# A change to a kernel

A Trainium2 kernel in raw Bass. Each change is traced through the code before it is run; then its result is given, and at the end why.

## The inputs

The reference program's inputs, by name, type and shape:

~~~text
x: float32 [64, 128, 128]
adj: float32 [128, 128]
L0_gnn_W: float32 [128, 128]
L0_gnn_b_lin: float32 [128]
L0_gnn_b: float32 [128]
L0_ffn_Wg: float32 [8, 128]
L0_ffn_bg: float32 [8]
L0_ffn_W1: float32 [8, 512, 128]
L0_ffn_b1: float32 [8, 512]
L0_ffn_W2: float32 [8, 128, 512]
L0_ffn_b2: float32 [8, 128]
L1_gnn_Wg0: float32 [128, 128]
L1_gnn_bg0: float32 [128]
L1_gnn_Wg1: float32 [128, 128]
L1_gnn_bg1: float32 [128]
L1_gnn_Wih: float32 [4, 512, 128]
L1_gnn_Whh: float32 [4, 512, 128]
L1_gnn_bih: float32 [4, 512]
L1_gnn_bhh: float32 [4, 512]
L1_ffn_router_w: float32 [8, 128]
L1_ffn_w1: float32 [8, 128, 128]
L1_ffn_b1: float32 [8, 128]
L1_ffn_w2: float32 [8, 128, 128]
L1_ffn_b2: float32 [8, 128]
L2_gnn_W_lin: float32 [128, 128]
L2_gnn_W_val: float32 [128, 128]
L2_gnn_a: float32 [4, 32]
L2_gnn_W_out: float32 [128, 128]
L2_gnn_src: int32 [256]
L2_gnn_dst: int32 [256]
L2_ffn_gate_w: float32 [128, 16]
L2_ffn_gate_b: float32 [16]
L2_ffn_w1: float32 [16, 128, 256]
L2_ffn_b1: float32 [16, 256]
L2_ffn_w2: float32 [16, 256, 128]
L2_ffn_b2: float32 [16, 128]
L2_ffn_gamma: float32 [128]
L2_ffn_beta: float32 [128]
L3_gnn_W: float32 [3, 128, 128]
L3_gnn_bias: float32 [128]
L3_ffn_gate_w: float32 [128, 8]
L3_ffn_gate_b: float32 [8]
L3_ffn_W1: float32 [8, 128, 256]
L3_ffn_b1: float32 [8, 256]
L3_ffn_W2: float32 [8, 256, 128]
L3_ffn_b2: float32 [8, 128]
~~~

## The kernel

This version passes the check below. Parts that the changes do not touch are left out, as marked.

~~~python
from contextlib import ExitStack
import concourse.bass as bass
from concourse import mybir
P = 128
NB = 64
GB = 4
NG = NB // GB
COLS = GB * P
EPS = 1e-5
HALF = P // 2
ALU = mybir.AluOpType
ACT = mybir.ActivationFunctionType
# ... lines 13 to 20 left out
        self.n, self.odd, self.least = n, odd, least
# ... lines 22 to 33 left out
def over_groups(engine, group, count=NG):
    first, end = group_number(0), group_number(count - 1)
    group(first, None, first.next())
# ... lines 37 to 42 left out
def over_groups_wide(engine, group, count=NG, head=2, tail=2):
# ... lines 44 to 54 left out
def over_groups_ahead(engine, group, reach, count=NG):
# ... lines 56 to 86 left out
    def sem(self, name):
        s = self.ctx.enter_context(self.nc.semaphore(f"{self.tag}_{name}"))
        self.sems.append(s)
        return s
# ... lines 91 to 101 left out
def split_experts(nc, tag, chip, keep, raw_count, K, turned):
# ... lines 103 to 105 left out
    with Phase(nc, tag) as ph:
        turn = [ph.bank(f"turn{i}") for i in range(4)]
# ... lines 108 to 112 left out
        def source(c):
            return turn[c % 4][:, :] if turned else raw[:, c * COLS:(c + 1) * COLS]
        @block.tensor
        def _(pe):
            if turned:
                pe.wait_ge(chip.raw_loaded, raw_count)
                for c in range(CHUNKS):
# ... lines 120 to 122 left out
                    for b in range(GB):
                        mm = pe.transpose(tile_of(turn[c % 4], b), tile_of(raw[:, c * COLS:(c + 1) * COLS], b),
# ... lines 125 to 127 left out
        def _(scalar):
            scalar.wait_ge(chip.raw_loaded, raw_count)
            for c in range(CHUNKS):
                if turned:
                    scalar.wait_ge(w_turned, c + 1)
                scalar.activation(high[:, c * COLS:(c + 1) * COLS], source(c), ACT.Copy).then_inc(w_high, 1)
# ... lines 134 to 142 left out
def mixture(nc, tag, chip, split, tables, E, HT, act, weighting, residual):
    K = E * HT
    NH = 8
    SCALE, HALVES, DOWN = 1, 2, 5
    S_OUT, S_BACK, S_ADD, S_FINISH = DOWN, DOWN + 1, DOWN + 2, DOWN + 4
    if K > 8:
        S_BACK, S_ADD, S_FINISH = DOWN + 2, DOWN + 4, DOWN + 8
    U = K // 8
    if K < 32:
        LEAD = 2
        S_STATS, S_AGGREGATE, S_NORMAL = 0, U, 3 * U + U // 2
        S_TURN, S_TAKE, S_LOW, S_GATE, S_LOGITS, S_TOP, S_EXPERTS = U, 2 * U, 3 * U, 4 * U, 5 * U, 6 * U, 7 * U
        S_ROUTE, S_EXP, S_WEIGHTS, S_TAKE_WEIGHTS = (0, 2 * U, 3 * U, 4 * U, 4 * U + U // 2), U, 7 * U - 1, 8 * U - 1
    else:
        LEAD = 1
        S_STATS, S_AGGREGATE, S_NORMAL = 3, 5, 20
        S_TURN, S_TAKE, S_LOW, S_GATE, S_LOGITS, S_TOP, S_EXPERTS = 0, 1, 2, 4, 6, 7, 8
        S_ROUTE, S_EXP, S_WEIGHTS, S_TAKE_WEIGHTS = (10, 14, 16, 17, 18), 12, 24, 27
    POOLED = (1, 3, 5, 7)
    NS = 4
    THIRDS = 3 * E if 3 * E <= 32 else 96
    full = weighting != "pair"
    A_END = 2 + full
    B_END = A_END + 2
    C_END = B_END + 2
    D_END = C_END + 4 * (weighting == "renormed")
    STEPS = D_END + 7
    b1 = tables["b1"]
    layernorm = residual == "layernorm"
    x = chip.x
    def lows(k, pooled):
        mine = [i for i in range(NH) if (i in POOLED) == pooled]
        return k // NH * len(mine) + sum(i < k % NH for i in mine)
    def is_pooled(k):
        return k % NH in POOLED
    high, low = split
    held = NG if LEAD == 2 else 2
    xt_low_guard = nc.sbuf_tensor(f"{tag}_xt_low", [P, held * COLS], F32R, side="right")
    xt_low = xt_low_guard.__enter__()
    def turned(buf, g):
        return group_of(buf, g) if LEAD == 2 else buf[:, g.odd * COLS:(g.odd + 1) * COLS]
    with Phase(nc, tag) as ph:
        sb, bank, sem = ph.sb, ph.bank, ph.sem
        norm = Norm(ph, chip)
        xn = norm.xn
        xt_high = sb("xt_high", [P, held * COLS], F32R)
        xt = sb("xt", [P, COLS])
        selector = sb("selector", [3 * E, E * P], BF16)
        b2s = [sb(f"b2_{n}", [3 * E, P], BF16) for n in range(3)]
        logits = sb("logits", [P, GB, E])
        top = sb("top", [P, GB, 8])
        top_at = sb("top_at", [P, GB, 8], U32)
        top_atf = sb("top_atf", [P, GB, 2])
        shifted = sb("shifted", [P, GB, 2])
        pair = sb("pair", [P, GB, 2])
        if full:
            all_shifted = sb("all_shifted", [P, GB, E])
            all_exp = sb("all_exp", [P, GB, E])
        total = sb("total", [P, GB])
        inverse = sb("inverse", [P, GB])
        hot = sb("hot", [P, GB, 2, E])
        thirds = sb("thirds", [P, GB, THIRDS], BF16)
        scratches = [sb(f"scratch{i}", [P, 1]) for i in range(4)]
        own_weights = [sb(f"own_weights{i}", [3 * E, COLS], BF16) for i in range(2)]
        hid = [sb(f"hid{i}", [P, COLS]) for i in range(NS)]
        scaled = [sb(f"scaled{i}", [P, COLS]) for i in range(NS)]
        hid_high = [sb(f"hid_high{i}", [P, COLS], F32R) for i in range(NH)]
        hid_low = [sb(f"hid_low{i}", [P, COLS], F32R) for i in range(NH)]
        out_t = sb("out_t", [P, COLS])
        b2_left = out_t[0:3 * E, 0:P]
        if layernorm:
            normed = out_t
            mix_stats = sb("mix_stats", [P, GB, 6])
            mix_moments = sb("mix_moments", [P, GB, 2])
            mix_var = sb("mix_var", [P, GB])
            mix_rstd = sb("mix_rstd", [P, GB])
        up = [bank(f"up{i}") for i in range(UPS)]
        spread = [bank(f"spread{i}") for i in range(2)]
        down = [bank(f"down{i}") for i in range(2)]
        turn = bank("turn")
# ... lines 223 to 228 stand in the diff
        top_ready = sem("top_ready")
        top_at_ready = sem("top_at_ready")
        step = sem("step")
        exp_ready = sem("exp_ready")
        thirds_clear = sem("thirds_clear")
        thirds_turned = sem("thirds_turned")
        weights_ready = sem("weights_ready")
        selector_step = sem("selector_step")
        b2_step = sem("b2_step")
        up_ready = sem("up_ready")
        hid_ready = sem("hid_ready")
        scaled_ready = sem("scaled_ready")
        high_ready = sem("high_ready")
        low_ready = {False: sem("low_ready"), True: sem("low_ready_pool")}
        down_ready = sem("down_ready")
        spread_ready = sem("spread_ready")
        out_ready = sem("out_ready")
        back_ready = sem("back_ready")
        added = sem("added")
        if layernorm:
            mix_step = sem("mix_step")
            mix_rstd_step = sem("mix_rstd_step")
            mix_out = sem("mix_out")
        def wait_low(engine, g, k):
            p = is_pooled(k)
            engine.wait_ge(low_ready[p], g * lows(K, p) + (lows(k, p) + 1))
        def tiles(engine, stages, extra, prepare):
            def group(g, ahead):
                for k in range(K):
                    for stage, lag in stages:
                        if k >= lag:
                            stage(g, k - lag)
                        elif g.least:
                            stage(g.last(), K + k - lag)
                    if g.least:
                        extra(g.last(), k)
                    prepare(ahead, k)
            over_groups_ahead(engine, group, 3)
            end = group_number(NG - 1)
            for k in range(K):
                for stage, lag in stages:
                    if k < lag:
                        stage(end, K + k - lag)
                extra(end, k)
        block = nc.Block()
        block.__enter__()
        @block.tensor
        def _(pe):
            def turn_tokens(h):
                pe.wait_ge(norm.xn_ready, h + 1)
                if h.least:
                    pe.wait_ge(xt_ready, h.n)
                for b in range(GB):
                    mm = pe.transpose(tile_of(turn, b), tile_of(xn[h.odd], b), chip.ident)
                mm.then_inc(turn_ready, 1)
            def gate_products(h, weights_before):
                pe.wait_ge(xt_ready, h + 1)
                if weights_before is not None:
                    pe.wait_ge(weights_ready, weights_before)
                for b in range(GB):
                    mm = pe.matmul(small[:, b * E:(b + 1) * E], tile_of(xt, b), tables["gates"], start=True, stop=True)
                mm.then_inc(gate_ready, 1)
            def turn_weights(h, logits_before):
                pe.wait_ge(step, h * STEPS + STEPS)
                pe.wait_ge(logits_ready, logits_before)
                for b in range(GB):
                    mm = pe.transpose(tile_of(small[0:THIRDS, :].bitcast(BF16), b), thirds[:, b, :], chip.ident_bf[:, :])
                mm.then_inc(thirds_turned, 1)
            def prepare(ahead, k):
                one, lead = ahead(1), ahead(LEAD)
                if lead and k == S_TURN:
                    turn_tokens(lead)
                if lead and k == S_GATE:
                    gate_products(lead, lead - (LEAD - 1))
                if one and k == S_WEIGHTS:
                    turn_weights(one, one + LEAD if lead else NG)
            def first_product(g, k):
                if k >= UPS or g.least:
# ... lines 307 to 318 stand in the diff
                        pe.wait_ge(scaled_ready, (g * E + (e - 1)) * HT)
                    pe.matmul(spread[e % 2][:, :], selector[:, e * P:(e + 1) * P], own_weights[g.odd][:, :],
                              start=True, stop=True).then_inc(spread_ready, 1)
            def second_product(g, k):
                bank = down[g.odd][:, :]
                if k == 0:
                    if g.least >= 2:
                        pe.wait_ge(added, g - 1)
                    for n in range(3):
                        pe.matmul(bank, b2s[n][:, :], own_weights[g.odd][:, :], start=(n == 0), stop=False)
                    if residual != "plain":
                        pe.matmul(bank, chip.ident_r, turned(xt_high, g), start=False, stop=False)
                        pe.matmul(bank, chip.ident_r, turned(xt_low, g), start=False, stop=False)
                wait_low(pe, g, k)
                w = slice((K + k) * P, (K + k + 1) * P)
                n = k % NH
                pe.matmul(bank, high[:, w], hid_high[n][:, :], start=False, stop=False)
                pe.matmul(bank, high[:, w], hid_low[n][:, :], start=False, stop=False)
                pe.matmul(bank, low[:, w], hid_high[n][:, :], start=False, stop=(k == K - 1))\
                    .then_inc(down_ready, 1)
            def turn_back(g, k):
                if k == S_BACK:
                    pe.wait_ge(out_ready, g + 1)
# ... lines 342 to 350 stand in the diff
            if LEAD == 2:
                turn_tokens(second)
# ... lines 353 to 371 stand in the diff
                    scalar.activation(all_exp[:, :, :], all_shifted[:, :, :], ACT.Exp)
                scalar.activation(pair[:, :, :], shifted[:, :, :], ACT.Exp).then_inc(exp_ready, 1)
            def take_weights(h):
                scalar.wait_ge(thirds_turned, h + 1)
                if h.least >= 2:
                    scalar.wait_ge(spread_ready, (h - 1) * E)
                    scalar.wait_ge(down_ready, (h - 2) * K + 1)
                scalar.activation(own_weights[h.odd][:, :], small[0:3 * E, :].bitcast(BF16)[:, 0:COLS], ACT.Copy)\
                    .then_inc(weights_ready, 1)
            def prepare(ahead, k):
                one, lead = ahead(1), ahead(LEAD)
# ... lines 383 to 389 stand in the diff
                scalar.wait_ge(scaled_ready, g * K + (k + 1))
                if k >= NH or g.least:
                    scalar.wait_ge(down_ready, g * K + (k - NH + 1))
                scalar.activation(hid_high[k % NH][:, :], scaled[k % NS][:, :], ACT.Copy).then_inc(high_ready, 1)
            def activate(g, k):
                scalar.wait_ge(up_ready, g * K + (k + 1))
                if k >= NS or g.least:
                    scalar.wait_ge(scaled_ready, g * K + (k - NS + 1))
                scalar.activation(hid[k % NS][:, :], up[k % UPS][:, :], act, bias=b1[:, k:k + 1])\
                    .then_inc(hid_ready, 1)
            def take_out(g, k):
                if k == S_OUT:
                    scalar.wait_ge(down_ready, g * K + K)
                    if g.least:
                        scalar.wait_ge(back_ready, g.n)
                        if layernorm:
# ... lines 406 to 416 stand in the diff
        def _(dve):
            def split_b2():
                dve.tensor_copy(b2_left, tables["b2"]).then_inc(b2_step, 1)
                dve.wait_ge(b2_step, 1)
                for n in range(3):
                    dve.tensor_copy(b2s[n][:, :], b2_left).then_inc(b2_step, 1)
                    dve.wait_ge(b2_step, 2 * n + 2)
                    if n < 2:
                        dve.tensor_tensor(b2_left, b2_left, b2s[n][:, :], ALU.subtract).then_inc(b2_step, 1)
                        dve.wait_ge(b2_step, 2 * n + 3)
            def normalise(h):
# ... lines 428 to 433 stand in the diff
                    dve.wait_ge(step, (h - 1) * STEPS + A_END)
                dve.tensor_tensor(logits[:, :, :], small[:, 0:GB * E].rearrange("p (b e) -> p b e", b=GB),
                                  tables["gate_bias"].unsqueeze(1).to_broadcast([P, GB, E]), ALU.add)\
                    .then_inc(logits_ready, 1)
            def largest(h):
                wait_apart(dve, logits_ready, h + 1, scratches[0])
                for b in range(GB):
                    op = dve.max(top[:, b, :], logits[:, b, :])
                op.then_inc(top_ready, 1)
            def experts_of(h):
                wait_apart(dve, top_ready, h + 1, scratches[1])
                for b in range(GB):
                    op = dve.max_index(top_at[:, b, :], top[:, b, :], logits[:, b, :])
                op.then_inc(top_at_ready, 1)
            def over_pair(ap):
                return ap.unsqueeze(2).to_broadcast([P, GB, 2])
            def route(h, part):
                at = [{0: 0, 1: A_END, 2: B_END, 3: C_END, 4: D_END}[part]]
                def then(op):
                    op.then_inc(step, 1)
                    at[0] += 1
                def wait_steps():
                    dve.wait_ge(step, h * STEPS + at[0])
                if part == 0:
                    dve.wait_ge(top_at_ready, h + 1)
                    if h.least:
                        dve.wait_ge(step, h * STEPS)
                    then(dve.tensor_copy(top_atf[:, :, :], top_at[:, :, 0:2]))
                    if h.least:
                        dve.wait_ge(exp_ready, h.n)
                    if full:
                        then(dve.tensor_tensor(all_shifted[:, :, :], logits[:, :, :],
                                               top[:, :, 0:1].to_broadcast([P, GB, E]), ALU.subtract))
                    then(dve.tensor_tensor(shifted[:, :, :], top[:, :, 0:2],
                                           top[:, :, 0:1].to_broadcast([P, GB, 2]), ALU.subtract))
                if part == 1:
                    dve.wait_ge(exp_ready, h + 1)
                    then(dve.reduce_sum(total[:, :], (all_exp if full else pair)[:, :, :], AX.X))
                    wait_steps()
                    then(dve.reciprocal(inverse[:, :], total[:, :]))
                if part == 2:
                    wait_steps()
                    then(dve.tensor_tensor(pair[:, :, :], pair[:, :, :], over_pair(inverse[:, :]), ALU.mult))
                    then(dve.tensor_tensor(hot[:, :, :, :],
                                           chip.numbers[:, 0:E].unsqueeze(1).unsqueeze(1).to_broadcast([P, GB, 2, E]),
                                           top_atf[:, :, :].unsqueeze(3).to_broadcast([P, GB, 2, E]), ALU.is_equal))
                if part == 3 and weighting == "renormed":
                    wait_steps()
                    then(dve.reduce_sum(total[:, :], pair[:, :, :], AX.X))
                    wait_steps()
                    then(dve.tensor_scalar(total[:, :], total[:, :], 1e-12, None, ALU.max))
                    wait_steps()
                    then(dve.reciprocal(inverse[:, :], total[:, :]))
                    wait_steps()
                    then(dve.tensor_tensor(pair[:, :, :], pair[:, :, :], over_pair(inverse[:, :]), ALU.mult))
                if part == 4:
                    wait_steps()
                    then(dve.tensor_tensor(hot[:, :, :, :], hot[:, :, :, :],
                                           pair[:, :, :].unsqueeze(3).to_broadcast([P, GB, 2, E]), ALU.mult))
                    wait_steps()
                    left = hot[:, :, 0, :]
                    then(dve.tensor_tensor(left, left, hot[:, :, 1, :], ALU.add))
                    if h.least:
                        dve.wait_ge(thirds_turned, h.n)
                    for n in range(3):
                        third = thirds[:, :, n * E:(n + 1) * E]
                        wait_steps()
                        then(dve.tensor_copy(third, left))
                        if n < 2:
                            wait_steps()
                            then(dve.tensor_tensor(left, left, third, ALU.subtract))
            def prepare(ahead, k):
                one, lead, three = ahead(1), ahead(LEAD), ahead(3)
                if three and k == S_STATS:
                    norm.statistics(dve, three)
                if three and k == S_AGGREGATE:
                    norm.aggregate(dve, three)
                if three and k == S_NORMAL:
                    normalise(three)
# ... lines 513 to 518 stand in the diff
                    largest(lead)
                if lead and k == S_EXPERTS:
                    experts_of(lead)
            def scale(g, k):
                dve.wait_ge(hid_ready, g * K + (k + 1))
                if k % HT == 0:
                    dve.wait_ge(spread_ready, g * E + (k // HT + 1))
                if k >= NS or g.least:
                    wait_low(dve, g, k - NS)
                dve.tensor_tensor(scaled[k % NS][:, :], hid[k % NS][:, :], spread[k // HT % 2][:, :], ALU.mult)\
                    .then_inc(scaled_ready, 1)
            def low_half(g, k):
                if is_pooled(k):
                    return
                dve.wait_ge(high_ready, g * K + (k + 1))
                if k >= NH or g.least:
                    dve.wait_ge(down_ready, g * K + (k - NH + 1))
                dve.tensor_tensor(hid_low[k % NH][:, :], scaled[k % NS][:, :], hid_high[k % NH][:, :].bitcast(F32),
                                  ALU.subtract).then_inc(low_ready[False], 1)
            def add_out(g, k):
                if k == S_ADD and not layernorm:
                    dve.wait_ge(back_ready, g + 1)
                    dve.tensor_tensor(group_of(x, g), group_of(x, g), down[g.odd][:, :], ALU.add).then_inc(added, 1)
                if k == S_ADD and layernorm:
                    if g.least:
                        dve.wait_ge(mix_rstd_step, g * 2)
                    wait_apart(dve, back_ready, g + 1, scratches[2])
                    for b in range(GB):
                        op = dve.bn_stats(mix_stats[:, b, :], tile_of(down[g.odd], b))
                    op.then_inc(mix_step, 1)
                    wait_apart(dve, mix_step, g * 2 + 1, scratches[3])
                    for b in range(GB):
                        op = dve.bn_aggr(mix_moments[:, b, :], mix_stats[:, b, :])
                    op.then_inc(mix_step, 1)
                if k == S_FINISH and layernorm:
                    dve.wait_ge(mix_rstd_step, g * 2 + 2)
                    for b in range(GB):
                        op = dve.tensor_scalar(tile_of(normed, b), tile_of(down[g.odd], b),
                                               mix_moments[:, b, 0:1], mix_rstd[:, b:b + 1], ALU.subtract, ALU.mult)
                    op.then_inc(added, 1)
            first, second, third = (group_number(n) for n in range(3))
            norm.moments(dve, first)
# ... lines 561 to 566 stand in the diff
            largest(first)
            experts_of(first)
            dve.wait_ge(thirds_clear, 1)
            for part in range(5):
# ... lines 571 to 576 stand in the diff
            tiles(dve, ((scale, SCALE), (low_half, HALVES)), add_out, prepare)
# ... lines 578 to 584 stand in the diff
                if ahead(3) and k == S_AGGREGATE:
                    norm.deviation(pool, ahead(3))
                if ahead(LEAD) and k == S_LOW:
                    low_tokens(ahead(LEAD))
            def low_half(g, k):
                if not is_pooled(k):
                    return
                pool.wait_ge(high_ready, g * K + (k + 1))
                if k >= NH or g.least:
                    pool.wait_ge(down_ready, g * K + (k - NH + 1))
                pool.tensor_tensor(hid_low[k % NH][:, :], scaled[k % NS][:, :], hid_high[k % NH][:, :].bitcast(F32),
                                   ALU.subtract).then_inc(low_ready[True], 1)
            def outer_norm(g, k):
                if not layernorm:
                    return
                wide = by_graph(normed[:, :])
                if k == S_ADD + 1:
                    if g.least:
                        pool.wait_ge(added, g.n)
                    pool.wait_ge(mix_step, g * 2 + 2)
                    pool.tensor_tensor(mix_var[:, :], mix_moments[:, :, 1], chip.eps[:, :], ALU.add)\
                        .then_inc(mix_rstd_step, 1)
                    pool.wait_ge(mix_rstd_step, g * 2 + 1)
                    pool.tensor_tensor(mix_rstd[:, :], mix_var[:, :], chip.minus_half[:, :], ALU.pow)\
                        .then_inc(mix_rstd_step, 1)
                if k == S_FINISH + 1:
                    pool.wait_ge(added, g + 1)
                    pool.tensor_tensor(wide, wide, tables["gamma"].unsqueeze(1).to_broadcast([P, GB, P]),
                                       ALU.mult).then_inc(mix_out, 1)
                if k == S_FINISH + 5:
                    pool.wait_ge(mix_out, g * 3 + 1)
                    pool.tensor_tensor(wide, wide, tables["beta"].unsqueeze(1).to_broadcast([P, GB, P]),
                                       ALU.add).then_inc(mix_out, 1)
                if k == S_FINISH + 9:
                    pool.wait_ge(mix_out, g * 3 + 2)
                    xg = group_of(x, g)
                    pool.tensor_tensor(xg, xg, normed[:, :], ALU.add).then_inc(mix_out, 1)
            first, second, third = (group_number(n) for n in range(3))
            norm.deviation(pool, first)
            norm.deviation(pool, second)
            pool.memset(thirds[:, :, :], 0.0).then_inc(thirds_clear, 1)
            pool.memset(selector[:, :], 0.0).then_inc(selector_step, 1)
            rows = selector[:, :].rearrange("r (e p) -> r e p", p=P)
            for n in range(3):
                pool.wait_ge(selector_step, n + 1)
                pool.affine_select(out=rows, in_=rows, compare_op=ALU.not_equal, fill=1.0, base=-n * E,
                                   pattern=[[-1, E], [0, P]], channel_multiplier=1).then_inc(selector_step, 1)
            low_tokens(first)
            norm.deviation(pool, third)
            if LEAD == 2:
                low_tokens(second)
            tiles(pool, ((low_half, HALVES),), outer_norm, prepare)
        block.__exit__(None, None, None)
    xt_low_guard.__exit__(None, None, None)
class Norm:
    def __init__(self, ph, chip):
        self.x, self.minus_half, self.eps = chip.x, chip.minus_half, chip.eps
        self.scratch = ph.sb("scratch", [P, 1])
        self.stats, self.means, self.var_eps, self.rstd, self.xn = (
            [ph.sb(f"{name}{i}", shape) for i in range(2)] for name, shape in (
                ("stats", [P, GB, 6]), ("means", [P, GB, 2]), ("var_eps", [P, GB]), ("rstd", [P, GB]),
                ("xn", [P, COLS])))
        self.stats_step = ph.sem("stats_step")
        self.rstd_step = ph.sem("rstd_step")
        self.xn_ready = ph.sem("xn_ready")
    def moments(self, dve, h):
        self.statistics(dve, h)
        self.aggregate(dve, h)
    def statistics(self, dve, h):
        if h.least >= 2:
            dve.wait_ge(self.xn_ready, h - 1)
        for b in range(GB):
            op = dve.bn_stats(self.stats[h.odd][:, b, :], graph_of(self.x, h, b))
        op.then_inc(self.stats_step, 1)
    def aggregate(self, dve, h):
        stats, means = self.stats[h.odd], self.means[h.odd]
        wait_apart(dve, self.stats_step, h * 2 + 1, self.scratch)
        for b in range(GB):
            op = dve.bn_aggr(means[:, b, :], stats[:, b, :])
        op.then_inc(self.stats_step, 1)
# ... lines 665 to 681 left out
def attention(nc, chip, ins, load_next):
    with Phase(nc, "att") as ph:
# ... lines 684 to 686 left out
        xt = ph.sb("xt", [P, COLS])
# ... lines 688 to 697 left out
        turn, project, turn_h, scores, turn_p, mix = (ph.bank(n) for n in
                                                      ("turn", "project", "turn_h", "scores", "turn_p", "mix"))
        loaded = ph.sem("loaded")
        turn_ready = ph.sem("turn_ready")
        xt_ready = ph.sem("xt_ready")
# ... lines 703 to 722 left out
        def _(pe):
            def turn_tokens(h):
                pe.wait_ge(norm.xn_ready, h + 1)
                if h.least:
                    pe.wait_ge(xt_ready, h.n)
                for b in range(GB):
                    mm = pe.transpose(tile_of(turn, b), tile_of(xn[h.odd], b), chip.ident)
                mm.then_inc(turn_ready, 1)
            def projection(h):
                pe.wait_ge(xt_ready, h + 1)
                if h.least:
                    pe.wait_ge(ht_ready, h.n)
                pe.matmul(project[:, :], weight[:, :], xt[:, :], start=True, stop=True).then_inc(project_ready, 1)
# ... lines 736 to 780 left out
        def _(scalar):
            def take_turned(h):
                scalar.wait_ge(turn_ready, h + 1)
                if h.least:
                    scalar.wait_ge(project_ready, h.n)
                scalar.activation(xt[:, :], turn[:, :], ACT.Copy).then_inc(xt_ready, 1)
# ... lines 787 to 791 left out
            def take_turned_h(h):
# ... lines 793 to 795 left out
                scalar.activation(hn[h.odd][:, :], turn_h[:, :], ACT.Copy).then_inc(hn_ready, 1)
# ... lines 797 to 805 left out
            def take_probs(g):
# ... lines 807 to 809 left out
                scalar.activation(prob_t[:, :], turn_p[:, :], ACT.Copy).then_inc(prob_t_ready, 1)
            def group(g, ahead):
                one, two = ahead(1), ahead(2)
                exponentials(g)
                if two:
                    take_turned(two)
# ... lines 816 to 820 left out
            for n in range(2):
                take_turned(group_number(n))
# ... lines 823 to 826 left out
        def _(dve):
# ... lines 828 to 857 left out
            def normalise(h):
                if h.least >= 2:
                    dve.wait_ge(turn_ready, h - 1)
# ... lines 861 to 890 left out
def three_hops(nc, chip, ins, load_next):
    with Phase(nc, "hops") as ph:
# ... lines 893 to 946 left out
        def _(scalar):
            def group(g, ahead):
                for b in (0, 2):
                    take(scalar, lambda o, i: scalar.activation(o, i, ACT.Copy), near_ready, g, b)
# ... lines 951 to 1003 left out
def convolutions(nc, chip, ins, hidden, lstm_w, lstm_loaded):
    with Phase(nc, "conv") as ph:
# ... lines 1006 to 1012 left out
        first = ph.sb("first", [P, COLS])
        second = ph.sb("second", [P, COLS])
# ... lines 1015 to 1048 left out
        def _(pe):
# ... lines 1050 to 1061 left out
            def second_projection(g):
# ... lines 1063 to 1065 left out
                for b in range(GB):
                    mm = pe.matmul(tile_of(project1, b), tile_of(first, b), w1[:, :], start=True, stop=True)
                mm.then_inc(project1_ready, 1)
            def second_gathers(g):
# ... lines 1070 to 1072 left out
                for b in range(GB):
                    mm = pe.matmul(tile_of(gather1, b), tile_of(second, b), chip.adj_t[:, :], start=True, stop=True)
# ... lines 1075 to 1091 left out
        def _(scalar):
            def take_near(h):
# ... lines 1094 to 1096 left out
                scalar.activation(near[:, :], gather[:, :], ACT.Copy).then_inc(near_ready, 1)
            def take_first(h):
# ... lines 1099 to 1101 left out
                scalar.activation(first[:, :], first_sum[:, :], ACT.Relu).then_inc(first_ready, 1)
# ... lines 1103 to 1118 left out
        def _(dve):
# ... lines 1120 to 1129 left out
            def add_bias1(g):
# ... lines 1131 to 1133 left out
                dve.tensor_tensor(by_graph(second[:, :]), by_graph(project1[:, :]),
# ... lines 1135 to 1162 left out
def lstms(nc, chip, hidden, lstm_w, lstm_loaded, load_next):
    with Phase(nc, "lstm") as ph:
# ... lines 1165 to 1171 left out
        turned = ph.sem("turned")
        weights_ready = ph.sem("weights_ready")
        gate_ready = ph.sem("gate_ready")
# ... lines 1175 to 1216 left out
        def _(pe):
            pe.wait_ge(lstm_loaded, 32)
            for c in range(8):
                if c >= 8:
                    pe.wait_ge(weights_ready, c - 7)
# ... lines 1222 to 1224 left out
                mm.then_inc(turned, 1)
            pe.wait_ge(weights_ready, 8)
            def unit(p, graphs, pair, s, c, units, later, gates_before, opening):
# ... lines 1228 to 1232 left out
                for j in gates_of(s):
                    mm = pe.matmul(as_windows(gates[c][j], p, graphs), weight[:, ((p - 1) * 4 + j) * P:((p - 1) * 4 + j + 1) * P],
                                   windows(p, graphs, pair, c, s), start=True, stop=(s == 0))
                    if s == 0:
                        mm.then_inc(gate_ready, 1)
                if s:
                    pe.wait_ge(state_ready, units - 1)
                    for j in gates_of(s):
                        at = (16 + (p - 1) * 4 + j) * P
                        pe.matmul(columns(gates[c][j], p, graphs), weight[:, at:at + P], columns(state[c], p, graphs),
                                  start=False, stop=True).then_inc(gate_ready, 1)
# ... lines 1244 to 1251 left out
        def _(scalar):
            for c in range(8):
                scalar.wait_ge(turned, c + 1)
                scalar.activation(weight[:, c * COLS:(c + 1) * COLS], gates[c // 4][c % 4][:, :], ACT.Copy)\
                    .then_inc(weights_ready, 1)
            def unit(p, graphs, pair, s, c, units, later, gates_before, opening):
                if not (p == 1 and opening):
                    scalar.wait_ge(state_ready, units - 1)
                for n, j in enumerate(gates_of(s)):
                    scalar.wait_ge(gate_ready, gates_before + (n + 1))
# ... lines 1262 to 1295 left out
def add_hidden(nc, chip, hidden):
    with Phase(nc, "fold") as ph:
        copy = [ph.sb(f"copy{i}", [P, COLS]) for i in range(2)]
        turn = [ph.bank(f"turn{i}") for i in range(2)]
        copy_ready = ph.sem("copy_ready")
        turn_ready = ph.sem("turn_ready")
# ... lines 1302 to 1305 left out
        def _(scalar):
            def group(g, behind, ahead):
                if g.least >= 2:
                    scalar.wait_ge(turn_ready, g - 1)
                scalar.activation(copy[g.odd][:, :], group_of(hidden, g), ACT.Copy).then_inc(copy_ready, 1)
            over_groups_wide(scalar, group)
        @block.tensor
        def _(pe):
            def group(g, behind, ahead):
# ... lines 1315 to 1317 left out
                for b in range(GB):
                    mm = pe.transpose(tile_of(turn[g.odd], b), tile_of(copy[g.odd], b), chip.ident)
                mm.then_inc(turn_ready, 1)
            over_groups_wide(pe, group)
        @block.vector
        def _(dve):
            def group(g, behind, ahead):
                dve.wait_ge(turn_ready, g + 1)
                dve.tensor_tensor(group_of(chip.x, g), group_of(chip.x, g), turn[g.odd][:, :], ALU.add)\
# ... lines 1327 to 1488 left out
def edge_scores(nc, chip, t, load_next):
    with Phase(nc, "esco") as ph:
        norm = Norm(ph, chip)
        xn = norm.xn
        xt = ph.sb("xt", [P, COLS])
# ... lines 1494 to 1496 left out
        turn, queries, values, score = (ph.bank(n) for n in ("turn", "queries", "values", "score"))
        sums = [ph.bank(f"sums{i}") for i in range(2)]
        turn_ready = ph.sem("turn_ready")
        xt_ready = ph.sem("xt_ready")
# ... lines 1501 to 1523 left out
        def _(pe):
            def turn_tokens(h):
                pe.wait_ge(norm.xn_ready, h + 1)
                if h.least:
                    pe.wait_ge(xt_ready, h.n)
                for b in range(GB):
                    mm = pe.transpose(tile_of(turn, b), tile_of(xn[h.odd], b), chip.ident)
                mm.then_inc(turn_ready, 1)
            def project(h):
                pe.wait_ge(xt_ready, h + 1)
                if h.least:
                    pe.wait_ge(query_taken, h.n)
                for b in range(GB):
                    mm = pe.matmul(tile_of(queries, b), tile_of(xt, b), t.weights[:, 0:P], start=True, stop=True)
# ... lines 1538 to 1540 left out
                for b in range(GB):
                    mm = pe.matmul(tile_of(values, b), tile_of(xt, b), t.weights[:, P:2 * P], start=True, stop=True)
# ... lines 1543 to 1579 left out
        def _(scalar):
            def take_turned(h):
                scalar.wait_ge(turn_ready, h + 1)
                if h.least:
                    scalar.wait_ge(value_ready, h.n)
                scalar.activation(xt[:, :], turn[:, :], ACT.Copy).then_inc(xt_ready, 1)
            def take_query(h):
# ... lines 1587 to 1589 left out
                scalar.activation(query[:, :], queries[:, :], ACT.Copy).then_inc(query_taken, 1)
            def small(h):
                for i in range(2):
# ... lines 1593 to 1595 left out
                    scalar.activation(small_sum[i][:, :], sums[i][:, :], ACT.Copy, scale=LRELU).then_inc(small_ready, 1)
            def group(g, ahead):
                one, two = ahead(1), ahead(2)
                if two:
                    take_turned(two)
# ... lines 1601 to 1604 left out
            take_turned(group_number(0))
            take_query(group_number(0))
            take_turned(group_number(1))
# ... lines 1608 to 1611 left out
        def _(dve):
            def normalise(h):
                if h.least >= 2:
                    dve.wait_ge(turn_ready, h - 1)
# ... lines 1616 to 1652 left out
def edge_softmax(nc, chip, t):
    with Phase(nc, "esof") as ph:
# ... lines 1655 to 1662 left out
        turned, back, of_node, of_edge, sum_node, sum_edge = (ph.bank(n) for n in (
            "turned", "back", "of_node", "of_edge", "sum_node", "sum_edge"))
# ... lines 1665 to 1670 left out
        def _(pe):
            for r in range(2):
                for e in range(ET):
                    mm = pe.transpose(turned[:, r * EDGES + e * P:r * EDGES + (e + 1) * P],
# ... lines 1675 to 1702 left out
        def _(dve):
# ... lines 1704 to 1706 left out
            dve.tensor_copy(rows[:, :, :], tiles(turned)).then_inc(step, 1)
# ... lines 1708 to 1728 left out
def edge_sums(nc, chip, t):
    with Phase(nc, "esum") as ph:
# ... lines 1731 to 1775 left out
        def _(scalar):
            def group(g, ahead):
# ... lines 1778 to 1780 left out
                scalar.activation(summed[:, :], sums[:, :], ACT.Copy).then_inc(summed_ready, 1)
# ... lines 1782 to 1807 left out
def setup(nc, chip, ins, keep, x_from):
# ... lines 1809 to 1849 left out
    with Phase(nc, "setup") as ph:
# ... lines 1851 to 1854 left out
        turned, gates_turned, adj_turned = ph.bank("turned"), ph.bank("gates_turned"), ph.bank("adj_turned")
# ... lines 1856 to 1904 left out
        def _(pe):
# ... lines 1906 to 1908 left out
            pe.transpose(turned[:, 0:n_rows], rows[:, :], chip.ident[0:n_rows, 0:n_rows]).then_inc(turn_done, 1)
# ... lines 1910 to 1915 left out
        def _(dve):
            dve.wait_ge(turn_done, 5)
            dve.tensor_copy(chip.columns[:, :], turned[:, 0:n_rows]).then_inc(columns_ready, 1)
# ... lines 1919 to 1935 left out
def load_experts(engine, chip, w1, w2, turned):
    tiles = w1.shape[0] * w1.shape[2] // P if not turned else w1.shape[0] * w1.shape[1] // P
    first = chip.raw[:, 0:tiles * P].rearrange("p (e f) -> p e f", e=w1.shape[0])
    second = chip.raw[:, tiles * P:2 * tiles * P]
    if turned:
        first = chip.raw[:, 0:tiles * P].rearrange("p (r f) -> p r f", f=P)
        engine.dma_start(first, w1.rearrange("e (t h) d -> h (e t) d", h=P)).then_inc(chip.raw_loaded, 16)
        second = second.rearrange("p (e f) -> p e f", e=w2.shape[0])
        engine.dma_start(second, w2.rearrange("e d h -> d e h")).then_inc(chip.raw_loaded, 16)
    else:
        engine.dma_start(first, w1.rearrange("e d h -> d e h")).then_inc(chip.raw_loaded, 16)
        second = second.rearrange("p (r f) -> p r f", f=P)
        engine.dma_start(second, w2.rearrange("e (t h) d -> h (e t) d", h=P)).then_inc(chip.raw_loaded, 16)
EXPERTS = {"L0": ("L0_ffn_W1", "L0_ffn_W2", 8, 4, ACT.Relu, "pair", "plain", True),
# ... lines 1950 to 1952 left out
def program(nc, ins, out, layers=("G0", "L0", "G1", "L1", "G2", "L2", "G3", "L3")):
    with ExitStack() as keep:
# ... lines 1955 to 1962 left out
        for name in ("0", "1", "2", "3"):
            w1, w2, E, HT, act, weighting, residual, turned = EXPERTS["L" + name]
            raw = nc.sbuf_tensor(f"raw_experts{name}", [P, 2 * E * HT * P], F32, side="right")
            chip.raw = raw.__enter__()
            def load(engine, w1=w1, w2=w2, turned=turned):
                load_experts(engine, chip, ins[w1], ins[w2], turned)
# ... lines 1969 to 1977 left out
            if "L" + name in layers:
                with ExitStack() as halves:
                    split = split_experts(nc, "split" + name, chip, halves, count, E * HT, turned)
# ... lines 1981 to 2016 left out
~~~

## The check

Each version is built for the chip and then run in the instruction-level simulator with its race detector on. The run must end, and the outputs must be finite and agree with the reference within bounds. A version can fail by a data race, a semaphore race, a deadlock, NaN or inf, wrong values, a read of memory that it has not written, or a refusal by the build. The simulator fills memory that was never written with NaN and refuses most reads of bytes that still belong to an earlier tile.

## Change 1, to the kernel above

~~~diff
--- before.py
+++ after.py
@@ -223,6 +223,7 @@
         small = bank("small")
         turn_ready = sem("turn_ready")
         xt_ready = sem("xt_ready")
+        xt_high_ready = sem("xt_high_ready")
         xt_low_ready = sem("xt_low_ready")
         gate_ready = sem("gate_ready")
         logits_ready = sem("logits_ready")
@@ -307,12 +308,13 @@
                     pe.wait_ge(hid_ready, g * K + (k - UPS + 1))
                 if k == 0:
                     pe.wait_ge(xt_low_ready, g + 1)
-                    pe.wait_ge(weights_ready, g + 1)
                 w = slice(k * P, (k + 1) * P)
                 bank = up[k % UPS][:, :]
                 pe.matmul(bank, high[:, w], turned(xt_high, g), start=True, stop=False)
                 pe.matmul(bank, high[:, w], turned(xt_low, g), start=False, stop=False)
                 pe.matmul(bank, low[:, w], turned(xt_high, g), start=False, stop=True).then_inc(up_ready, 1)
+                if k == 0:
+                    pe.wait_ge(weights_ready, g + 1)
                 if k % HT == 0:
                     e = k // HT
                     if e >= 2 or g.least:
@@ -342,9 +344,6 @@
                     for b in range(GB):
                         mm = pe.transpose(tile_of(down[g.odd], b), tile_of(out_t, b), chip.ident)
                     mm.then_inc(back_ready, 1)
-            pe.wait_ge(selector_step, 4)
-            pe.wait_ge(b2_step, 6)
-            pe.wait_ge(thirds_clear, 1)
             first, second = group_number(0), group_number(1)
             turn_tokens(first)
             gate_products(first, None)
@@ -353,19 +352,18 @@
             turn_weights(first, 1)
             if LEAD == 2:
                 gate_products(second, 1)
+            pe.wait_ge(selector_step, 4)
+            pe.wait_ge(b2_step, 6)
             tiles(pe, ((first_product, 0), (second_product, DOWN)), turn_back, prepare)
         @block.scalar
         def _(scalar):
-            def take_turned(h):
-                scalar.wait_ge(turn_ready, h + 1)
-                if h.least:
-                    scalar.wait_ge(gate_ready, h.n)
-                    scalar.wait_ge(xt_low_ready, h.n)
+            def high_tokens(h):
+                scalar.wait_ge(xt_ready, h + 1)
                 if h.least >= 2 and LEAD == 1:
                     scalar.wait_ge(up_ready, (h - 1) * K)
                     scalar.wait_ge(down_ready, (h - 2) * K + 1)
-                scalar.activation(xt[:, :], turn[:, :], ACT.Copy)
-                scalar.activation(turned(xt_high, h), turn[:, :], ACT.Copy).then_inc(xt_ready, 1)
+                    scalar.wait_ge(xt_low_ready, h - 1)
+                scalar.activation(turned(xt_high, h), xt[:, :], ACT.Copy).then_inc(xt_high_ready, 1)
             def exponentials(h):
                 scalar.wait_ge(step, h * STEPS + A_END)
                 if full:
@@ -383,7 +381,7 @@
                 if one and k == S_EXP:
                     exponentials(one)
                 if lead and k == S_TAKE:
-                    take_turned(lead)
+                    high_tokens(lead)
                 if one and k == S_TAKE_WEIGHTS:
                     take_weights(one)
             def high_half(g, k):
@@ -406,11 +404,11 @@
                             scalar.wait_ge(mix_out, g * 3)
                     scalar.activation(out_t[:, :], down[g.odd][:, :], ACT.Copy).then_inc(out_ready, 1)
             first, second = group_number(0), group_number(1)
-            take_turned(first)
-            if LEAD == 2:
-                take_turned(second)
+            high_tokens(first)
             exponentials(first)
             take_weights(first)
+            if LEAD == 2:
+                high_tokens(second)
             scalar.wait_ge(b2_step, 6)
             tiles(scalar, ((high_half, HALVES), (activate, 0)), take_out, prepare)
         @block.vector
@@ -428,6 +426,12 @@
                 if h.least >= 2:
                     dve.wait_ge(turn_ready, h - 1)
                 norm.normalise(dve, h)
+            def take_plain(h):
+                dve.wait_ge(turn_ready, h + 1)
+                if h.least:
+                    dve.wait_ge(gate_ready, h.n)
+                    dve.wait_ge(xt_low_ready, h.n)
+                dve.tensor_copy(xt[:, :], turn[:, :]).then_inc(xt_ready, 1)
             def take_logits(h):
                 dve.wait_ge(gate_ready, h + 1)
                 if h.least:
@@ -513,6 +517,8 @@
                 for part in range(5):
                     if one and k == S_ROUTE[part]:
                         route(one, part)
+                if lead and k == S_TAKE:
+                    take_plain(lead)
                 if lead and k == S_LOGITS:
                     take_logits(lead)
                 if lead and k == S_TOP:
@@ -561,6 +567,7 @@
             norm.moments(dve, second)
             normalise(first)
             normalise(second)
+            take_plain(first)
             split_b2()
             norm.moments(dve, third)
             take_logits(first)
@@ -571,6 +578,7 @@
                 route(first, part)
             normalise(third)
             if LEAD == 2:
+                take_plain(second)
                 take_logits(second)
                 largest(second)
                 experts_of(second)
@@ -578,7 +586,7 @@
         @block.gpsimd
         def _(pool):
             def low_tokens(h):
-                pool.wait_ge(xt_ready, h + 1)
+                pool.wait_ge(xt_high_ready, h + 1)
                 pool.tensor_tensor(turned(xt_low, h), xt[:, :], turned(xt_high, h).bitcast(F32),
                                    ALU.subtract).then_inc(xt_low_ready, 1)
             def prepare(ahead, k):
~~~

### Trace

1. Hunks in order.
- H1: new semaphore `xt_high_ready`.
- H2: in `first_product`, `pe.wait_ge(weights_ready, g + 1)` moves below the three `up` matmuls, still above the `spread` matmul.
- H3: PE prologue loses the waits on `selector_step`, `b2_step`, `thirds_clear`.
- H4: the `selector_step` and `b2_step` waits return before `tiles`. `take_turned` becomes `high_tokens`: reads SBUF `xt` instead of bank `turn`, writes `xt_high`, increments `xt_high_ready`. Waits on `turn_ready`, `gate_ready` and `xt_low_ready >= h.n` go; `xt_low_ready >= h - 1` is added for LEAD 1.
- H5: scalar `prepare` calls `high_tokens` at `S_TAKE`.
- H6: scalar prologue moves `high_tokens(second)` after `take_weights(first)`.
- H7: new DVE `take_plain`: `turn` to `xt`, increments `xt_ready`.
- H8: DVE `prepare` calls it at `S_TAKE`, after the route parts.
- H9, H10: DVE prologue gains `take_plain(first)` and `take_plain(second)`.
- H11: pool `low_tokens` waits on `xt_high_ready`.

2. Operands. DVE copies fp32 PSUM `turn` [128, 512] into fp32 SBUF `xt`, one PSUM input. ScalarE reads fp32 SBUF and writes F32R `xt_high`, which the activation still produces. No buffer grows. One semaphore is added; the phase shows about forty, and the Trainium skill's overview "Trainium Architecture — The Big Picture" gives 256 per core. The semaphores held outside the phase are left out.

3. `xt` chain. `take_plain(h)` writes and increments `xt_ready`. Readers: PE `gate_products` (waits `xt_ready >= h + 1`), scalar `high_tokens` (the same wait), pool `low_tokens` (waits `xt_high_ready >= h + 1`, which follows `xt_ready`). Can `take_plain(h)` overwrite `xt` too early? It waits `gate_ready >= h` (PE reads of h-1 done) and `xt_low_ready >= h`. The low of h-1 waited `xt_high_ready >= h`, so the scalar read of h-1 had completed as well. For h=1: gate 1, low 1. For h=15: gate 15, low 15. All three readers are covered.

4. Bank `turn`. Only DVE reads it now. `turn_tokens(h)` waits `xt_ready >= h.n`, raised on completion of the copy of h-1, and the copy waits `turn_ready >= h + 1`. No two engines meet on the bank.

5. `xt_high` overwrite. For LEAD 2, `held = NG`, so each group has its own columns. For LEAD 1 the slot is `h.odd`, last used by h-2. For h=2, K=32: `up_ready >= 32` covers first products of group 0, `down_ready >= 1` covers the residual matmuls at k=0 of group 0, and the new `xt_low_ready >= 1` covers pool's read. For h=1 the slot is fresh. PE reads `xt_high` after `xt_low_ready >= g + 1`, which follows `xt_high_ready >= g + 1`.

6. `xt_low` overwrite for LEAD 1. `low_tokens(h)` formerly inherited the `up_ready` and `down_ready` waits through the scalar increment. It now waits `xt_high_ready`, raised by the instruction that sits behind those same waits, so the inheritance holds.

7. Dropped `thirds_clear` wait on PE. PE reads `thirds` in `turn_weights` after `step >= STEPS`. DVE runs `dve.wait_ge(thirds_clear, 1)` before `route(first, part)`, so every `step` increment follows the memset's completion. The padding columns beyond 3E are written before PE reads them.

8. Moved `selector_step` and `b2_step` waits. PE reads `selector` only in `first_product`, `b2s` only in `second_product`; both run inside `tiles`, after the waits. The prologue reads `xn`, `xt`, gates, `thirds`. `out_t`, aliased by `b2_left`, is read by PE only in `turn_back`.

9. Moved `weights_ready` wait. The `up` matmuls read `high`, `low`, `xt_high`, `xt_low`, not `own_weights`. At k=0 the wait precedes the `spread` matmul, and `second_product(g, 0)` comes at k=5, later. Did the wait shield `up`? That bank is guarded by `hid_ready`. In `take_weights` scalar does nothing with `up`. Scalar issues `take_weights(g)` before any `activate(g, ·)`, so the wait is met without a cycle.

10. Bank `small` in the prologue. `gate_products(first)` writes; `take_logits(first)` reads after `gate_ready`; `turn_weights(first, 1)` waits `logits_ready >= 1`; `take_weights(first)` reads after `thirds_turned`; `gate_products(second, 1)` waits `weights_ready >= 1`. For LEAD 1, `gate_products(h, h)` waits `weights_ready >= h`. None of this ran through the removed waits.

11. Prologue deadlock, LEAD 2. DVE: `take_plain(0)` needs turn 1, which needs `xn_ready` 1 from `normalise(first)`, earlier. PE: turn0, gate0 (`xt_ready` 1), turn1, `turn_weights(0)` (step), gate1 (`xt_ready` 2, weights 1). Scalar: high0, exp0, weights0, high1. DVE `route(first)` needs exp0, which follows high0 only. `normalise(third)` needs `turn_ready >= 1` and `deviation(third)` from pool, which follows low0 (high0 done) and needs `moments(third)`, earlier on DVE. `take_plain(1)` needs turn 2, gate 1, low 1, all available. Then gate1, high1, low1, `take_logits(second)`. Had high1 stayed before exp0, scalar would block DVE's route; H6 removes exactly that cycle.

12. Steady state, K=32, LEAD 1: turn 0, take 1, low 2, gate 4, logits 6. In group g, lead g+1. DVE at k=1 waits turn g+2 (PE k=0), gate g+1 and low g+1 (previous group). Scalar at k=1, after `activate(g, 1)`, waits for DVE's copy, which follows `scale(g, 0)` (needs `activate(g, 0)`, `spread`) and `low_half(g-1, 31)`, pooled and skipped. Scalar then waits `up_ready >= g*32`, `down_ready >= (g-1)*32 + 1`, both past. DVE at k=1 depends on nothing scalar issues after its k=1 `prepare`.

13. Steady state, K<32. With U=1 (K=8): turn 1, take 2, low 3, gate 4, logits 5; `S_ROUTE` = (0, 2, 3, 4, 4), `S_EXP` = 1. At k=2 DVE runs `route(one, 1)`, needing exp from scalar k=1, then `take_plain(g+2)`, needing PE's k=1 turn. Scalar at k=2 waits for that copy after `high_half(g, 0)` and `activate(g, 2)`; DVE's `low_half(g, 0)` at k=2 needs only that `high_half`. PE's k=1 turn needs `xn_ready >= g+3`, from `normalise` at k=3 of the group before. With U=2 the order is turn 2, take 4, low 6, gate 8, the same shape. The last lead, 15, is taken on all engines under the same `lead` test, so counts match at 16.

14. DVE neighbours. `take_plain` touches only `turn` and `xt`; `split_b2`, the route steps and `take_logits` touch neither. The previous write of `xt` is ordered through the `gate_ready` wait. In `take_logits`, `logits` reuse is guarded by its own `step` wait. Scalar neighbours use other buffers. The bodies of `ahead` and the group arithmetic are left out; `h - 1` and `h.n` are forms already used in `take_weights` and `turn_tokens`.

15. Values. Both copies are exact fp32 moves up to the F32R write, so `xt_high` is rounded from the same numbers, and `xt_low = xt - xt_high` is unchanged.

16. No fault was found. The riskiest new access is DVE overwriting `xt` while scalar still reads it, closed by `dve.wait_ge(xt_low_ready, h.n)` through `pool.wait_ge(xt_high_ready, h + 1)`. Next is PE's read of `thirds`, closed transitively in step 7. The forecast is a pass.

Verdict before the run: it passes the check (chance of passing: 88 in 100).

### Result

The version passed the check.

## Why change 1 passed

A near version failed with a data race:

~~~text
PsumBankConflict: PSUM bank conflict (core 0): Activation READ(mix0_turn) and the earlier DVE READ(mix0_turn) both use PSUM bank 6, partitions 0-31, and nothing orders them: the earlier instruction is DVE instruction #401 and engine Activation is only synchronized with DVE instructions through #396.
Prior Instruction I-5877 : DVE TensorCopy wait:S[mix0_turn_ready]>=1 out=[dt.float32@mix0_xt_set:[[512, 128], [1, 512]]] in=[dt.float32@mix0_turn_set:[[512, 128], [1, 512]]]  update:S[mix0_xt_ready]++1
[cut]
~~~

From that version to this one:

~~~diff
--- before.py
+++ after.py
@@ -280,5 +280,4 @@
                 if h.least:
                     pe.wait_ge(xt_ready, h.n)
-                    pe.wait_ge(xt_high_ready, h.n)
                 for b in range(GB):
                     mm = pe.transpose(tile_of(turn, b), tile_of(xn[h.odd], b), chip.ident)
@@ -359,11 +358,11 @@
         @block.scalar
         def _(scalar):
-            def take_turned(h):
-                scalar.wait_ge(turn_ready, h + 1)
+            def high_tokens(h):
+                scalar.wait_ge(xt_ready, h + 1)
                 if h.least >= 2 and LEAD == 1:
                     scalar.wait_ge(up_ready, (h - 1) * K)
                     scalar.wait_ge(down_ready, (h - 2) * K + 1)
                     scalar.wait_ge(xt_low_ready, h - 1)
-                scalar.activation(turned(xt_high, h), turn[:, :], ACT.Copy).then_inc(xt_high_ready, 1)
+                scalar.activation(turned(xt_high, h), xt[:, :], ACT.Copy).then_inc(xt_high_ready, 1)
             def exponentials(h):
                 scalar.wait_ge(step, h * STEPS + A_END)
@@ -383,5 +382,5 @@
                     exponentials(one)
                 if lead and k == S_TAKE:
-                    take_turned(lead)
+                    high_tokens(lead)
                 if one and k == S_TAKE_WEIGHTS:
                     take_weights(one)
@@ -406,9 +405,9 @@
                     scalar.activation(out_t[:, :], down[g.odd][:, :], ACT.Copy).then_inc(out_ready, 1)
             first, second = group_number(0), group_number(1)
-            take_turned(first)
-            if LEAD == 2:
-                take_turned(second)
+            high_tokens(first)
             exponentials(first)
             take_weights(first)
+            if LEAD == 2:
+                high_tokens(second)
             scalar.wait_ge(b2_step, 6)
             tiles(scalar, ((high_half, HALVES), (activate, 0)), take_out, prepare)
@@ -588,5 +587,4 @@
         def _(pool):
             def low_tokens(h):
-                pool.wait_ge(xt_ready, h + 1)
                 pool.wait_ge(xt_high_ready, h + 1)
                 pool.tensor_tensor(turned(xt_low, h), xt[:, :], turned(xt_high, h).bitcast(F32),
~~~

The easiest place to break was PSUM bank `turn`. The old `take_turned` read it twice, both times from ScalarE, so one engine's queue held both reads. Splitting the two copies across engines removes that protection.

The passing version leaves DVE as the only reader, through `dve.tensor_copy(xt[:, :], turn[:, :])`. ScalarE's `high_tokens` runs `scalar.wait_ge(xt_ready, h + 1)` and then reads SBUF `xt[:, :]`. PE rewrites the bank only after `pe.wait_ge(xt_ready, h.n)`.

The near version kept `scalar.wait_ge(turn_ready, h + 1)` and `scalar.activation(turned(xt_high, h), turn[:, :], ACT.Copy)`. DVE and ScalarE were then released by the same `turn_ready` increment with nothing between them. The message names this pair: an Activation READ and the DVE READ I-5877 of `mix0_turn`, bank 6, partitions 0-31, with Activation synchronized with DVE only through #396 while the copy is #401.

The rule is that two engines must not access one bank and quadrant unordered, even when both only read. The message states it. The Trainium skill's "PSUM — Partial Sum Buffer" agrees and reports error 1004 and wrong read data on trn2 for a ScalarE read against a VectorE read. Neither version's behaviour on a chip is shown: not run.

The trace in hindsight. Step 4 decided it: only DVE reads `turn` in `mixture`, which is the pairing the near version broke. Steps 3, 5 and 7 closed other new orderings.

Step 2 is false in "about forty": the printed lines of `mixture` and `Norm` declare 32 semaphores for the phase with layernorm and 29 without.

Step 2's semaphore total and steps 12 to 14 rested on left-out lines (`ahead`, group arithmetic, `normalise`). The simulator run settles that the build accepts the extra semaphore and that the schedule ends.

To carry over. When copies out of one PSUM bank are split between ScalarE and VectorE, check that the two reads are ordered by a semaphore, or that the second engine reads the SBUF copy after the first engine's increment. A shared wait on the producer does not order two readers of the same bank and quadrant.
